# A change to a kernel

A Trainium2 kernel in Tile for eight cores. Each change is traced through the code before it is run; then its result is given, and at the end why.

## The inputs

From the reference program:

~~~python
kernel_name = 'mk_recurrent_d1_jaxref_r4_74a9dc'
~~~

The reference program's inputs, by name, type and shape, before any split over the cores:

~~~text
L0_attn_x: bfloat16 [8, 512, 256]
L0_attn_Wq: bfloat16 [256, 256]
L0_attn_bq: bfloat16 [256]
L0_attn_Wdown: bfloat16 [256, 64]
L0_attn_bdown: bfloat16 [64]
L0_attn_Wup: bfloat16 [64, 512]
L0_attn_bup: bfloat16 [512]
L0_attn_Wout: bfloat16 [256, 256]
L0_attn_bout: bfloat16 [256]
L0_ffn_W_qkv: bfloat16 [256, 768]
L0_ffn_b_qkv: bfloat16 [768]
L0_ffn_W_gate: bfloat16 [256, 8]
L0_ffn_b_gate: bfloat16 [8]
L0_ffn_W_experts: bfloat16 [8, 256, 256]
L0_ffn_b_experts: bfloat16 [8, 256]
~~~

## The kernel

This version passes the check below.

~~~python
import ml_dtypes
import numpy as np
import concourse.bass as bass
import concourse.tile as tile
from concourse import mybir
from concourse.libnrt import (
    PhysicalAddress,
    get_dma_mask_from_physical,
    logical_to_physical_core_id,
)
_N_CORES = 8
F32 = mybir.dt.float32
BF16 = mybir.dt.bfloat16
ACTF = mybir.ActivationFunctionType
ALU = mybir.AluOpType
AX = mybir.AxisListType
ENG = mybir.EngineType
T, D, H, HD, E, DL = 512, 256, 16, 16, 8, 64
NT = T // 128
NG = 4
def input_shard_spec():
    return {"L0_attn_x": (("core_a", "core_b", "hbm"), None, None)}
def _view(t, off, dims):
    b = t[:] if not isinstance(t, bass.AP) else t
    return bass.AP(b.tensor, b.offset + off, [b.ap[0], *[list(d) for d in dims]])
def _route(arm):
    base = arm.logical - arm.logical % 8
    phys = lambda r: logical_to_physical_core_id(base + r, arm.node_id_4, trn_type="TRN2")
    dst = phys(0)
    masks = [get_dma_mask_from_physical(phys(r), dst) for r in range(8)]
    return arm.logical % 8, masks, PhysicalAddress.from_phys(dst, node_id=arm.node_id_4)
def kernel(tc: tile.TileContext, ins: dict, outs: list) -> None:
    nc = tc.nc
    ins = {k: v[tuple(slice(None) for _ in v.shape)] for k, v in ins.items()}
    x_in = ins["L0_attn_x"][0]
    out = outs[0][:, :, :]
    ident_d = nc.inline_tensor(np.eye(128, dtype=np.float32).astype(ml_dtypes.bfloat16), name="ident_c")
    ind_d = nc.inline_tensor(np.repeat(np.eye(8, dtype=np.float32), 16, axis=0).astype(ml_dtypes.bfloat16), name="ind_c")
    with (
        tc.tile_pool(name="const", bufs=1) as cp,
        tc.tile_pool(name="work", bufs=2) as wp,
        tc.tile_pool(name="pp", bufs=5) as pp,
        tc.tile_pool(name="dram", bufs=1, space=bass.MemoryType.DRAM) as dp,
    ):
        recv = cp.tile([128, 8, NT, D], BF16, name="recv")
        safe = cp.tile([1, 8, 8], F32, name="safe")
        again = cp.tile([128, 8, NT * D], BF16, name="again")
        with tc.collective(
            replica_groups=[list(range(8))], shared_outs=[recv[:], safe[:], again[:]], sems=NT + 3
        ) as cc:
            with tc.manual_schedule(engines={ENG.PE, ENG.SP}):
                _body(tc, nc, ins, x_in, out, ident_d, ind_d, cp, wp, pp, dp, recv, safe, again, cc)
def _body(tc, nc, ins, x_in, out, ident_d, ind_d, cp, wp, pp, dp, recv, safe, again, cc):
    pa = tc.tile_pool(name="pa", bufs=8, space=bass.MemoryType.PSUM)
    mp = pa.__enter__()
    x_sb = cp.tile([128, NT, D], BF16, name="x_sb")
    xv = x_in.rearrange("(t p) d -> p t d", p=128)
    nc.sync.dma_start(out=x_sb[:, 0:2, :], in_=xv[:, 0:2, :])
    nc.scalar.dma_start(out=x_sb[:, 2:4, :], in_=xv[:, 2:4, :])
    ident = cp.tile([128, 128], BF16, name="ident")
    nc.sync.dma_start(out=ident[:], in_=ident_d[:, :])
    wqkv = cp.tile([128, 2, 3 * D], BF16, name="wqkv")
    wqv = ins["L0_ffn_W_qkv"].rearrange("(k p) c -> p k c", p=128)
    nc.sync.dma_start(out=wqkv[:, 0, :], in_=wqv[:, 0, :])
    nc.scalar.dma_start(out=wqkv[:, 1, :], in_=wqv[:, 1, :])
    bqkv = cp.tile([1, 3 * D], BF16, name="bqkv")
    nc.scalar.dma_start(out=bqkv[:], in_=ins["L0_ffn_b_qkv"].unsqueeze(0))
    wg = cp.tile([128, 2, E], BF16, name="wg")
    nc.sync.dma_start(out=wg[:], in_=ins["L0_ffn_W_gate"].rearrange("(k p) c -> p k c", p=128))
    bg = cp.tile([128, E], BF16, name="bg")
    nc.sync.dma_start(out=bg[:], in_=ins["L0_ffn_b_gate"].unsqueeze(0).broadcast_to([128, E]))
    wdn = cp.tile([128, 2, DL], BF16, name="wdn")
    nc.sync.dma_start(out=wdn[:], in_=ins["L0_attn_Wdown"].rearrange("(k p) c -> p k c", p=128))
    bdn = cp.tile([1, DL], BF16, name="bdn")
    nc.sync.dma_start(out=bdn[:], in_=ins["L0_attn_bdown"].unsqueeze(0))
    wup = cp.tile([128, 2 * D], BF16, name="wup")
    nc.gpsimd.memset(wup[:], 0.0)
    nc.sync.dma_start(out=wup[0:DL, :], in_=ins["L0_attn_Wup"][:, :])
    nc.sync.dma_start(out=wup[DL:DL + 1, :], in_=ins["L0_attn_bup"].unsqueeze(0))
    wq = cp.tile([128, 2, D], BF16, name="wq")
    nc.sync.dma_start(out=wq[:], in_=ins["L0_attn_Wq"].rearrange("(k p) c -> p k c", p=128))
    bqb = cp.tile([128, D], BF16, name="bqb")
    nc.sync.dma_start(out=bqb[:], in_=ins["L0_attn_bq"].unsqueeze(0).broadcast_to([128, D]))
    we = cp.tile([128, 2, E, D], BF16, name="we")
    for k in range(2):
        nc.sync.dma_start(
            out=we[:, k, :, :],
            in_=ins["L0_ffn_W_experts"][:, k * 128:(k + 1) * 128, :].rearrange("e p f -> p e f"),
        )
    be = cp.tile([128, D], BF16, name="be")
    nc.gpsimd.memset(be[:], 0.0)
    nc.sync.dma_start(out=be[0:E, :], in_=ins["L0_ffn_b_experts"][:, :])
    nc.sync.dma_start(out=be[32:33, :], in_=ins["L0_ffn_b_qkv"][2 * D:3 * D].unsqueeze(0))
    wo = cp.tile([128, 2, D], BF16, name="wo")
    nc.sync.dma_start(out=wo[:], in_=ins["L0_attn_Wout"].rearrange("(k p) c -> p k c", p=128))
    bo = cp.tile([128, D], BF16, name="bo")
    nc.sync.dma_start(out=bo[:], in_=ins["L0_attn_bout"].unsqueeze(0).broadcast_to([128, D]))
    ones = cp.tile([1, 1], BF16, name="ones")
    nc.vector.memset(ones[:], 1.0)
    rall = cp.tile([128, 2, NT, H], F32, name="rall")
    ones_p = cp.tile([128, 1], BF16, name="ones_p")
    nc.vector.memset(ones_p[:], 1.0)
    eps = cp.tile([128, 1], F32, name="eps")
    nc.vector.memset(eps[:], 1e-5)
    kbd = [cp.tile([128, T // 16, 128], BF16, name=f"kbd{i}") for i in range(2)]
    vbd = [cp.tile([128, T // 16, 128], BF16, name=f"vbd{i}") for i in range(2)]
    warm = cp.tile([128, 512], BF16, name="warm")
    nc.vector.memset(warm[:], 0.0)
    nc.vector.memset(kbd[0][:], 0.0)
    ind = cp.tile([128, 8], BF16, name="ind")
    nc.gpsimd.dma_start(out=ind[:], in_=ind_d[:, :])
    latT = cp.tile([128, T], BF16, name="latT")
    nc.gpsimd.memset(latT[DL:128, :], 0.0)
    nc.gpsimd.memset(latT[DL:DL + 1, :], 1.0)
    vF = cp.tile([128, NT, H, HD + 1], BF16, name="vF")
    nc.gpsimd.memset(vF[:, :, :, HD:HD + 1], 1.0)
    cT = cp.tile([128, T], BF16, name="cT")
    nc.gpsimd.memset(cT[:], 0.0)
    nc.gpsimd.memset(cT[32:33, :], 1.0)
    io = cp.tile([128, E], F32, name="io")
    for e in range(E):
        nc.gpsimd.memset(io[:, e:e + 1], float(e))
    for z in (vbd[0], kbd[1], vbd[1]):
        nc.gpsimd.memset(z[:], 0.0)
    wps = mp.tile([128, 512], F32, name="wps", tag="b")
    for _ in range(10):
        nc.tensor.matmul(wps[:], lhsT=warm[:, 0:128], rhs=warm[:], start=True, stop=True)
    st = cp.tile([128, NT, 6], F32, name="st")
    mv = cp.tile([128, NT, 2], F32, name="mv")
    sd = cp.tile([128, NT], F32, name="sd")
    rstd = cp.tile([128, NT], F32, name="rstd")
    xn = cp.tile([128, NT, D], BF16, name="xn")
    xnT = cp.tile([128, 2, T], BF16, name="xnT")
    nc.scalar.activation(out=sd[:, 0:1], in_=eps[:], func=ACTF.Sqrt)
    for hf in range(2):
        h2 = slice(2 * hf, 2 * hf + 2)
        for t in (2 * hf, 2 * hf + 1):
            nc.vector.bn_stats(out=st[:, t, :], in_=x_sb[:, t, :])
            nc.vector.bn_aggr(out=mv[:, t, :], in_=st[:, t, :])
        nc.scalar.activation(out=sd[:, h2], in_=mv[:, h2, 1], func=ACTF.Sqrt, bias=eps[:, 0:1])
    edum = cp.tile([128, 1], F32, name="edum")
    nc.scalar.activation(out=edum[:], in_=sd[:, 3:4], func=ACTF.Exp, scale=0.0)
    def ln(hf):
        h2 = slice(2 * hf, 2 * hf + 2)
        nc.vector.reciprocal(out=rstd[:, h2], in_=sd[:, h2])
        pt = mp.tile([128, 2, 512], BF16, name="pt", tag="b")
        for t in (2 * hf, 2 * hf + 1):
            nc.vector.tensor_scalar(
                out=xn[:, t, :], in0=x_sb[:, t, :], scalar1=mv[:, t, 0:1], scalar2=rstd[:, t:t + 1],
                op0=ALU.subtract, op1=ALU.mult,
            )
            for k in range(2):
                nc.tensor.transpose(
                    out=pt[:, k, (t % 2) * 128:(t % 2 + 1) * 128], in_=xn[:, t, k * 128:(k + 1) * 128],
                    identity=ident[:]
                )
        nc.vector.tensor_copy(out=xnT[:, :, hf * 256:hf * 256 + 256], in_=pt[:, :, 0:256])
    def head(g, j):
        o, b = divmod(g, 2)
        return 8 * b + 2 * j + o
    bF = cp.tile([128, 4], F32, name="bF")
    bd = cp.tile([DL, 1], F32, name="bd")
    def biases():
        pbq = mp.tile([128, 512], F32, name="pbq", tag="b")
        for b in range(2):
            for i in range(2):
                nc.tensor.matmul(pbq[:, 2 * b + i:2 * b + i + 1],
                                 lhsT=bqkv[0:1, i * D + 128 * b:i * D + 128 * b + 128], rhs=ones[0:1, 0:1],
                                 start=True, stop=True)
        nc.tensor.matmul(pbq[0:DL, 8:9], lhsT=bdn[0:1, :], rhs=ones[0:1, 0:1], start=True, stop=True)
        nc.vector.tensor_copy(out=bF[:], in_=pbq[:, 0:4])
        nc.vector.tensor_copy(out=bd[:], in_=pbq[0:DL, 8:9])
    qkF = [cp.tile([128, 2, T], BF16, name=f"qkF{g}") for g in range(NG)]
    def projF(b, lo, hi):
        cs = slice(lo, hi)
        for i in range(2):
            ps = mp.tile([128, 512], F32, name="ps", tag="b")
            for k in range(2):
                nc.tensor.matmul(ps[:, 0:hi - lo], lhsT=wqkv[:, k, i * D + 128 * b:i * D + 128 * b + 128],
                                 rhs=xnT[:, k, cs], start=(k == 0), stop=(k == 1))
            bias = bF[:, 2 * b + i:2 * b + i + 1]
            if i == 1:
                nc.scalar.activation(out=qkF[b][:, i, cs], in_=ps[:, 0:hi - lo], func=ACTF.Identity, bias=bias)
            else:
                nc.vector.tensor_scalar(out=qkF[b][:, i, cs], in0=ps[:, 0:hi - lo], scalar1=bias, scalar2=None,
                                        op0=ALU.add)
        if hi == T:
            nc.sync.dma_start(out=qkF[2 + b][0:112, :, :], in_=qkF[b][16:128, :, :])
    def projVF(t2):
        ps = mp.tile([128, 512], F32, name="ps", tag="b")
        for t in (2 * t2, 2 * t2 + 1):
            for k in range(2):
                nc.tensor.matmul(
                    ps[:, (t % 2) * D:(t % 2 + 1) * D], lhsT=xnT[:, k, t * 128:(t + 1) * 128],
                    rhs=wqkv[:, k, 2 * D:3 * D], start=(k == 0), stop=(k == 1),
                )
        nc.vector.tensor_copy(
            out=vF[:, 2 * t2:2 * t2 + 2, :, 0:HD], in_=ps[:].rearrange("p (t h d) -> p t h d", t=2, h=H)
        )
    moe_sb = cp.tile([128, NT, D], F32, name="moe_sb")
    s_sb = cp.tile([128, NT, D], F32, name="s_sb")
    acc = {}
    def scores(us, sc):
        for kt in range(NT):
            for i, (c, g, j) in enumerate(us):
                r = slice(32 * j, 32 * j + 16)
                nc.tensor.matmul(
                    sc[:, i, kt * 128:(kt + 1) * 128], lhsT=qkF[g][r, 1, kt * 128:(kt + 1) * 128],
                    rhs=qkF[g][r, 0, c * 128:(c + 1) * 128], start=True, stop=True,
                )
    def pvmul(u, p):
        for c, g, j in (u,):
            if c not in acc:
                acc[c] = [accp.tile([128, H, HD + 1], F32, name="accF", tag="acc"), 0]
            a = acc[c][0]
            h = head(g, j)
            for kt in range(NT):
                nc.tensor.matmul(a[:, h, :], lhsT=p[:, kt * 128:(kt + 1) * 128], rhs=vF[:, kt, h, :],
                                 start=(kt == 0), stop=(kt == NT - 1))
            acc[c][1] += 1
            if c < NT - 1:
                if acc[c][1] == H:
                    fin1(c, 0, H)
            elif acc[c][1] == H // 2:
                fin1(c, 0, H // 2)
                fin2(c, 0, H // 2)
                store(c, 0, H // 2)
            elif acc[c][1] == H:
                fin1(c, H // 2, H)
                fin2(c, H // 2, H)
                store(c, H // 2, H)
    zs = [cp.tile([128, D], F32, name=f"z{c}") for c in range(NT)]
    ys = [cp.tile([128, D], BF16, name=f"y{c}") for c in range(NT)]
    def fin1(c, h0, h1):
        with tc.high_priority():
            a = acc[c][0]
            n = h1 - h0
            rec = rall[:, 0, c, h0:h1]
            nc.vector.reciprocal(out=rec, in_=a[:, h0:h1, HD])
            nc.vector.tensor_tensor(
                out=zs[c][:, h0 * HD:h1 * HD].rearrange("p (h d) -> p h d", h=n), in0=a[:, h0:h1, 0:HD],
                in1=rec.unsqueeze(2).broadcast_to([128, n, HD]), op=ALU.mult,
            )
    def fin2(c, h0=0, h1=H):
        cs = slice(h0 * HD, h1 * HD)
        n = (h1 - h0) * HD
        z, y = zs[c][:, cs], ys[c][:, cs]
        nc.vector.tensor_tensor(out=z, in0=z, in1=moe_sb[:, c, cs], op=ALU.add)
        th = wp.tile([128, D], F32, name="th")
        nc.scalar.activation(out=th[:, 0:n], in_=z, func=ACTF.Tanh, scale=0.5)
        u = wp.tile([128, D], F32, name="u")
        nc.vector.tensor_tensor(out=u[:, 0:n], in0=z, in1=s_sb[:, c, cs], op=ALU.mult)
        w = wp.tile([128, D], F32, name="w")
        nc.vector.scalar_tensor_tensor(out=w[:, 0:n], in0=th[:, 0:n], scalar=1.0, in1=u[:, 0:n], op0=ALU.add, op1=ALU.mult)
        nc.vector.tensor_tensor(out=y, in0=w[:, 0:n], in1=x_sb[:, c, cs], op=ALU.add)
        send(c, cs)
    def sem_of(c, cs):
        return cc.sems[c + (cs.start > 0)]
    def send(c, cs):
        for arm in tc.SwitchCoreId([ENG.Pool]):
            rank, masks, dst = _route(arm)
            cc.remote_dma(
                recv[:, rank, c, cs], ys[c][:, cs], remote_sem=sem_of(c, cs), pid=dst.pnc, routing_id=dst.rid,
                dma_engine_mask=masks[rank],
            )
    def store(c, h0=0, h1=H):
        cs = slice(h0 * HD, h1 * HD)
        ov = out.rearrange("r (c p) d -> c p r d", p=128)
        for arm in tc.SwitchCoreId([ENG.Pool, ENG.SP]):
            rank, masks, dst = _route(arm)
            if rank == 0:
                cc.wait_inc(sem_of(c, cs), sum(m.bit_count() for m in masks), acquire=[recv[:, :, c, cs]])
                nc.sync.dma_start(out=ov[c][:, :, cs], in_=recv[:, :, c, cs])
    NB = T // 8
    bo2 = cp.tile([128, D], F32, name="bo2")
    qd = cp.tile([128, NT, HD, H], BF16, name="qd")
    kd = cp.tile([128, NT, HD, H], BF16, name="kd")
    vn = cp.tile([128, NT, H, HD], BF16, name="vn")
    qD = dp.tile([T, D], BF16, name="qD")
    kD = dp.tile([T, D], BF16, name="kD")
    vD = dp.tile([T, D], BF16, name="vD")
    oD = dp.tile([T, D], BF16, name="oD")
    dD = dp.tile([T, H], F32, name="dD")
    qx = [cp.tile([128, NB // 2, H], BF16, name=f"qx{i}") for i in range(2)]
    def lat(hf):
        cs = slice(hf * 256, hf * 256 + 256)
        pl = mp.tile([128, 512], F32, name="pl", tag="b")
        for k in range(2):
            nc.tensor.matmul(pl[0:DL, 0:256], lhsT=wdn[:, k, :], rhs=xnT[:, k, cs], start=(k == 0), stop=(k == 1))
        nc.vector.tensor_scalar(out=latT[0:DL, cs], in0=pl[0:DL, 0:256], scalar1=bd[:, 0:1], scalar2=None, op0=ALU.add)
    def L_proj(t):
        ts_ = slice(t * 128, (t + 1) * 128)
        pk = mp.tile([128, 512], F32, name="pk", tag="b")
        nc.tensor.matmul(pk[:], lhsT=latT[:, ts_], rhs=wup[:], start=True, stop=True)
        pkv = pk[:].rearrange("p (g d) -> p g d", g=H)
        nc.scalar.copy(out=kd[:, t, :, :], in_=pkv[:, :, 0:16].rearrange("p g d -> p d g"))
        nc.scalar.copy(out=vn[:, t, :, :], in_=pkv[:, :, 16:32])
        pq = mp.tile([128, 512], F32, name="pq", tag="b")
        for k in range(2):
            nc.tensor.matmul(pq[:, 0:D], lhsT=xnT[:, k, ts_], rhs=wq[:, k, :], start=(k == 0), stop=(k == 1))
        nc.vector.tensor_tensor(
            out=qd[:, t, :, :], in0=pq[:, 0:D].rearrange("p (h d) -> p d h", h=H),
            in1=bqb[:].rearrange("p (h d) -> p d h", h=H), op=ALU.add,
        )
    def L_shuffle(hf):
        rows, tt = slice(hf * 256, hf * 256 + 256), slice(2 * hf, 2 * hf + 2)
        n = slice(hf * (NB // 2), (hf + 1) * (NB // 2))
        for sb, dr in ((kd, kD), (qd, qD), (vn, vD)):
            nc.sync.dma_start(out=dr[rows, :].rearrange("(t p) c -> p t c", p=128),
                              in_=sb[:, tt, :, :].rearrange("p t a b -> p t (a b)"))
        for eng, dr, bd_ in ((nc.sync, kD, kbd), (nc.gpsimd, vD, vbd)):
            src = dr[rows, :].rearrange("(n t) (d g) -> t d n g", t=8, d=16)
            for t8 in range(8):
                eng.dma_start(out=bd_[hf][16 * t8:16 * t8 + 16, :, 16 * t8:16 * t8 + 16], in_=src[t8])
            if dr is kD:
                nc.sync.dma_start(out=qx[hf][:], in_=qD[rows, :].rearrange("(n t) (d h) -> (t d) n h", t=8, d=16))
    et, dn = {}, {}
    def L_scores(hf, sc):
        for n in range(NB // 2):
            nc.tensor.matmul(sc[:, 0, n * H:(n + 1) * H], lhsT=kbd[hf][:, n, :], rhs=qx[hf][:, n, :], start=True, stop=True)
    def L_exp(hf, sc):
        et[hf] = wp.tile([128, NB // 2, H], BF16, name="et")
        nc.scalar.activation(out=et[hf][:].rearrange("p n h -> p (n h)"), in_=sc[:, 0, :], func=ACTF.Exp, scale=0.25)
    def L_pv(hf, sc):
        nc.tensor.matmul(sc[0:8, 1, :], lhsT=ind[:], rhs=et[hf][:].rearrange("p n h -> p (n h)"), start=True, stop=True)
        for n in range(NB // 2):
            nc.tensor.matmul(sc[:, 0, n * H:(n + 1) * H], lhsT=vbd[hf][:, n, :], rhs=et[hf][:, n, :], start=True, stop=True)
    def L_ev(hf, sc):
        rows = slice(hf * 256, hf * 256 + 256)
        dS = wp.tile([8, NB // 2, H], F32, name="dS")
        nc.vector.tensor_copy(out=dS[:].rearrange("p n h -> p (n h)"), in_=sc[0:8, 1, :])
        oS = wp.tile([128, NB // 2, H], BF16, name="oS")
        with tc.high_priority():
            nc.vector.tensor_copy(out=oS[:].rearrange("p n h -> p (n h)"), in_=sc[:, 0, :])
        nc.sync.dma_start(out=dD[rows, :].rearrange("(n t) h -> t n h", t=8), in_=dS[:])
        nc.sync.dma_start(out=oD[rows, :].rearrange("(n t) (d h) -> (t d) n h", t=8, d=16), in_=oS[:])
        dt_ = wp.tile([128, 2, H], F32, name="dt")
        nc.sync.dma_start(out=dt_[:], in_=dD[rows, :].rearrange("(t p) h -> p t h", p=128))
        ot = wp.tile([128, 2, HD, H], BF16, name="ot")
        nc.sync.dma_start(out=ot[:].rearrange("p t d h -> p t (d h)"), in_=oD[rows, :].rearrange("(t p) c -> p t c", p=128))
        dn[hf] = [dt_, ot]
    def L_tr(hf):
        dt_, ot = dn[hf]
        rc = rall[:, 1, 2 * hf:2 * hf + 2, :]
        nc.vector.reciprocal(out=rc, in_=dt_[:])
        o = wp.tile([128, 2, H, HD], BF16, name="oL")
        po = mp.tile([128, 2, 2, 256], BF16, name="po", tag="b")
        for i in range(2):
            nc.vector.tensor_tensor(out=o[:, i, :, :].rearrange("p h d -> p d h"), in0=ot[:, i, :, :],
                                    in1=rc[:, i, :].unsqueeze(1).broadcast_to([128, HD, H]), op=ALU.mult)
            for k in range(2):
                nc.tensor.transpose(out=po[:, i, k, 0:128], in_=_view(o, i * D + k * 128, [[1, 128]]), identity=ident[:])
        oT = wp.tile([128, 2, 2, 128], BF16, name="oT")
        nc.vector.tensor_copy(out=oT[:], in_=po[:, :, :, 0:128])
        dn[hf] = oT
    def L_out(hf):
        oT = dn[hf]
        pso = mp.tile([128, 2, D], F32, name="pso", tag="b")
        for i in range(2):
            for k in range(2):
                nc.tensor.matmul(pso[:, i, :], lhsT=oT[:, i, k, :], rhs=wo[:, k, :], start=(k == 0), stop=(k == 1))
        nc.vector.scalar_tensor_tensor(
            out=s_sb[:, 2 * hf:2 * hf + 2, :], in0=pso[:], scalar=0.5,
            in1=bo2[:].unsqueeze(1).broadcast_to([128, 2, D]), op0=ALU.mult, op1=ALU.add,
        )
    def gating1():
        pg = mp.tile([128, 512], F32, name="pg", tag="b")
        for t in range(NT):
            for k in range(2):
                nc.tensor.matmul(pg[:, t * E:(t + 1) * E], lhsT=xnT[:, k, t * 128:(t + 1) * 128],
                                 rhs=wg[:, k, :], start=(k == 0), stop=(k == 1))
        lg = cp.tile([128, NT, E], F32, name="lg")
        nc.vector.tensor_tensor(
            out=lg[:], in0=pg[:, 0:NT * E].rearrange("p (t e) -> p t e", t=NT),
            in1=bg[:].unsqueeze(1).broadcast_to([128, NT, E]), op=ALU.add,
        )
        m8 = cp.tile([128, NT, E], F32, name="m8")
        i8 = cp.tile([128, NT, E], mybir.dt.uint32, name="i8")
        for t in range(NT):
            nc.vector.max(out=m8[:, t, :], in_=lg[:, t, :])
            nc.vector.max_index(out=i8[:, t, :], in_max=m8[:, t, :], in_values=lg[:, t, :])
        idx = cp.tile([128, NT, 2], F32, name="idx")
        nc.vector.tensor_copy(out=idx[:], in_=i8[:, :, 0:2])
        dl = cp.tile([128, NT, E], F32, name="dl")
        nc.vector.tensor_tensor(out=dl[:], in0=lg[:], in1=m8[:, :, 0:1].broadcast_to([128, NT, E]), op=ALU.subtract)
        eg = cp.tile([128, NT, E], F32, name="eg")
        nc.scalar.activation(out=eg[:], in_=dl[:], func=ACTF.Exp)
        sg = cp.tile([128, NT], F32, name="sg")
        nc.vector.tensor_reduce(out=sg[:], in_=eg[:], axis=AX.X, op=ALU.add)
        rg = cp.tile([128, NT], F32, name="rg")
        nc.vector.reciprocal(out=rg[:], in_=sg[:])
        mk = cp.tile([128, NT, 2, E], F32, name="mk")
        iob = io[:].unsqueeze(1).broadcast_to([128, NT, E])
        for i in range(2):
            nc.vector.tensor_tensor(out=mk[:, :, i, :], in0=iob, in1=idx[:, :, i:i + 1].broadcast_to([128, NT, E]),
                                    op=ALU.is_equal)
        nc.vector.tensor_tensor(out=mk[:, :, 0, :], in0=mk[:, :, 0, :], in1=mk[:, :, 1, :], op=ALU.add)
        nc.vector.tensor_tensor(out=eg[:], in0=eg[:], in1=rg[:].unsqueeze(2).broadcast_to([128, NT, E]), op=ALU.mult)
        cb = cp.tile([128, NT, E], BF16, name="cb")
        nc.vector.tensor_tensor(out=cb[:], in0=eg[:], in1=mk[:, :, 0, :], op=ALU.mult)
        return cb
    def gating2(cb):
        pc = mp.tile([128, 1024], BF16, name="pc", tag="b")
        for t in range(NT):
            nc.tensor.transpose(out=pc[0:E, t * 128:(t + 1) * 128], in_=cb[:, t, :], identity=ident[:])
        nc.vector.tensor_copy(out=cT[0:E, :], in_=pc[0:E, 0:T])
        cd = dp.tile([E, T], BF16, name="cd")
        nc.sync.dma_start(out=cd[:], in_=cT[0:E, :])
        for hf in range(2):
            cbc = cp.tile([128, E, 256], BF16, name=f"cbc{hf}")
            nc.sync.dma_start(
                out=cbc[:], in_=cd[:, hf * 256:hf * 256 + 256].unsqueeze(0).broadcast_to([128, E, 256])
            )
            st_moe["b", hf] = cbc
            st_moe["xs", hf] = cp.tile([128, E, 2, 256], BF16, name=f"xs{hf}")
        return cT
    st_moe = {}
    def moe_xs(hf, e0):
        cbc, xs = st_moe["b", hf], st_moe["xs", hf]
        for e in range(e0, e0 + 4):
            nc.vector.tensor_tensor(
                out=xs[:, e, :, :], in0=xnT[:, :, hf * 256:hf * 256 + 256],
                in1=cbc[:, e, :].unsqueeze(1).broadcast_to([128, 2, 256]), op=ALU.mult
            )
    def moe_mm(t, part):
        cT, xs = st_moe["c"], st_moe["xs", t // 2]
        ts_ = slice(t * 128, (t + 1) * 128)
        if part == 0:
            st_moe[t] = mp.tile([128, 512], F32, name="pm", tag="b")
            nc.tensor.matmul(st_moe[t][:, 0:D], lhsT=cT[:, ts_], rhs=be[:], start=True, stop=False)
        pm = st_moe[t]
        for i in range((0, 5, 11)[part], (5, 11, 16)[part]):
            e, k = divmod(i, 2)
            nc.tensor.matmul(pm[:, 0:D], lhsT=xs[:, e, k, (t % 2) * 128:(t % 2) * 128 + 128], rhs=we[:, k, e, :],
                             start=False, stop=(i == 15))
        if part == 2:
            nc.vector.tensor_copy(out=moe_sb[:, t, :], in_=pm[:, 0:D])
    ok1 = cp.tile([128, 2, NT, H], BF16, name="ok1")
    ok = cp.tile([128, 2 * NT * H], BF16, name="ok")
    LO, HI = 1e-25, 1e25
    def check(lo, hi):
        o1 = ok1[:].rearrange("p a t h -> p (a t h)")[:, lo:hi]
        r = rall[:].rearrange("p a t h -> p (a t h)")[:, lo:hi]
        nc.vector.tensor_scalar(out=o1, in0=r, scalar1=LO, scalar2=None, op0=ALU.is_gt)
        nc.vector.scalar_tensor_tensor(out=ok[:, lo:hi], in0=r, scalar=HI, in1=o1, op0=ALU.is_lt, op1=ALU.mult)
    def guard():
        with (
            tc.tile_pool(name="fb", bufs=2, space=bass.MemoryType.PSUM, reuse_waits="tile") as fp,
            tc.tile_pool(name="fs", bufs=1, reuse_waits="tile") as fs,
        ):
            _guard(fp, fs)
    def _guard(fp, fs):
        N = 2 * NT * H
        pf = fp.tile([128, 512], F32, name="pf", tag="s")
        nc.tensor.matmul(pf[0:1, 0:N], lhsT=ones_p[:], rhs=ok[:], start=True, stop=True)
        mine = cp.tile([1, 8], F32, name="mine")
        nc.vector.tensor_reduce(out=mine[:], in_=pf[0:1, 0:N].rearrange("p (a b) -> p a b", a=8), axis=AX.X, op=ALU.min)
        sem = cc.sems[NT + 1]
        inc = cc.remote_dma_broadcast_einops(safe[:], mine[:], remote_sem=sem, repeat="R p f -> S p R f")
        cc.wait_inc(sem, 16, acquire=[safe[:]])
        low = cp.tile([1, 1], F32, name="low")
        nc.vector.tensor_reduce(out=low[:], in_=safe[:].rearrange("p r a -> p (r a)"), axis=AX.X, op=ALU.min)
        flag = cp.tile([1, 1], mybir.dt.int32, name="flag")
        nc.vector.tensor_scalar(out=flag[:], in0=low[:], scalar1=127.5, scalar2=None, op0=ALU.is_lt)
        bad = nc.values_load(flag[0:1, 0:1], min_val=0, max_val=1)
        with tc.If(bad > 0):
            fallback(fp, fs)
    def fallback(fp, fs):
        y2 = fs.tile([128, NT, D], BF16, name="y2")
        with tc.For_i(0, NT, 1) as t:
            row = lambda a: _view(a[:, bass.ds(t, 1)], 0, [[1, D]])
            S = fs.tile([128, H, H], F32, name="S")
            oL = fs.tile([128, D], F32, name="oL2")
            for h0 in (0, 8):
                prod = fs.tile([128, 8, H, HD], F32, name="prod")
                q = _view(qd[:, bass.ds(t, 1)], h0, [[1, 8], [0, H], [H, HD]])
                k = _view(kd[:, bass.ds(t, 1)], 0, [[0, 8], [1, H], [H, HD]])
                nc.vector.tensor_tensor(out=prod[:], in0=q, in1=k, op=ALU.mult)
                nc.vector.tensor_reduce(out=S[:, h0:h0 + 8, :], in_=prod[:], axis=AX.X, op=ALU.add)
            mx = fs.tile([128, H], F32, name="mx")
            nc.vector.tensor_reduce(out=mx[:], in_=S[:], axis=AX.X, op=ALU.max)
            nc.vector.tensor_tensor(out=S[:], in0=S[:], in1=mx[:].unsqueeze(2).broadcast_to([128, H, H]),
                                    op=ALU.subtract)
            nc.scalar.activation(out=S[:], in_=S[:], func=ACTF.Exp, scale=0.25)
            nc.vector.tensor_reduce(out=mx[:], in_=S[:], axis=AX.X, op=ALU.add)
            nc.vector.reciprocal(out=mx[:], in_=mx[:])
            nc.vector.tensor_tensor(out=S[:], in0=S[:], in1=mx[:].unsqueeze(2).broadcast_to([128, H, H]),
                                    op=ALU.mult)
            for h0 in (0, 8):
                prod = fs.tile([128, 8, HD, H], F32, name="prod")
                p_ = _view(S, h0 * H, [[H, 8], [0, HD], [1, H]])
                v_ = _view(vn[:, bass.ds(t, 1)], 0, [[0, 8], [1, HD], [HD, H]])
                nc.vector.tensor_tensor(out=prod[:], in0=p_, in1=v_, op=ALU.mult)
                nc.vector.tensor_reduce(out=oL[:, h0 * HD:(h0 + 8) * HD].rearrange("p (h d) -> p h d", h=8), in_=prod[:],
                                        axis=AX.X, op=ALU.add)
            ob = fs.tile([128, D], BF16, name="ob")
            nc.vector.tensor_copy(out=ob[:], in_=oL[:])
            po = fp.tile([128, 4, 128], BF16, name="po2", tag="tr")
            for k in range(2):
                nc.tensor.transpose(out=po[:, k, :], in_=ob[:, k * 128:(k + 1) * 128], identity=ident[:])
            oT = fs.tile([128, 2, 128], BF16, name="oT2")
            nc.vector.tensor_copy(out=oT[:], in_=po[:, 0:2, :])
            ps = fp.tile([128, 512], F32, name="ps2", tag="s")
            for k in range(2):
                nc.tensor.matmul(ps[:, 0:D], lhsT=oT[:, k, :], rhs=wo[:, k, :], start=(k == 0), stop=(k == 1))
            s2 = fs.tile([128, D], F32, name="s2")
            nc.vector.scalar_tensor_tensor(out=s2[:], in0=ps[:, 0:D], scalar=0.5, in1=bo2[:], op0=ALU.mult, op1=ALU.add)
            z = fs.tile([128, D], F32, name="z2")
            qc = fs.tile([128, NG, 128], BF16, name="qc")
            for g in range(NG):
                nr = 128 if g < 2 else 112
                nc.vector.tensor_copy(out=qc[0:nr, g, :], in_=qkF[g][0:nr, 0, bass.ds(t * 128, 128)])
            for g in range(NG):
                for j in range(4):
                    h, r = head(g, j), slice(32 * j, 32 * j + 16)
                    ps = fp.tile([128, 512], F32, name="ps2", tag="s")
                    nc.tensor.matmul(ps[:], lhsT=qc[r, g, :], rhs=qkF[g][r, 1, :],
                                     start=True, stop=True)
                    m1 = fs.tile([128, 1], F32, name="m1")
                    nc.vector.tensor_reduce(out=m1[:], in_=ps[:], axis=AX.X, op=ALU.max)
                    nc.vector.tensor_scalar(out=m1[:], in0=m1[:], scalar1=-0.25, scalar2=None, op0=ALU.mult)
                    p = fs.tile([128, 512], BF16, name="p2")
                    nc.scalar.activation(out=p[:], in_=ps[:], func=ACTF.Exp, scale=0.25, bias=m1[:, 0:1])
                    tr = fp.tile([128, 4, 128], BF16, name="po2", tag="tr")
                    for kt in range(NT):
                        nc.tensor.transpose(out=tr[:, kt, :], in_=p[:, kt * 128:(kt + 1) * 128], identity=ident[:])
                    pT = fs.tile([128, 4, 128], BF16, name="pT")
                    nc.vector.tensor_copy(out=pT[:], in_=tr[:])
                    pv = fp.tile([128, 512], F32, name="pv2", tag="pv")
                    for kt in range(NT):
                        nc.tensor.matmul(pv[:, 0:HD + 1], lhsT=pT[:, kt, :], rhs=vF[:, kt, h, :],
                                         start=(kt == 0), stop=(kt == NT - 1))
                    r1 = fs.tile([128, 1], F32, name="r1")
                    nc.vector.reciprocal(out=r1[:], in_=pv[:, HD:HD + 1])
                    nc.vector.tensor_scalar(out=z[:, h * HD:(h + 1) * HD], in0=pv[:, 0:HD], scalar1=r1[:, 0:1],
                                            scalar2=None, op0=ALU.mult)
            nc.vector.tensor_tensor(out=z[:], in0=z[:], in1=row(moe_sb), op=ALU.add)
            th = fs.tile([128, D], F32, name="th2")
            nc.scalar.activation(out=th[:], in_=z[:], func=ACTF.Tanh, scale=0.5)
            nc.vector.tensor_tensor(out=z[:], in0=z[:], in1=s2[:], op=ALU.mult)
            nc.vector.scalar_tensor_tensor(out=z[:], in0=th[:], scalar=1.0, in1=z[:], op0=ALU.add, op1=ALU.mult)
            nc.vector.tensor_tensor(out=row(y2), in0=z[:], in1=row(x_sb), op=ALU.add)
        sem = cc.sems[NT + 2]
        cc.remote_dma_broadcast_einops(again[:], y2[:].rearrange("p t d -> p (t d)"), remote_sem=sem,
                                       repeat="R p f -> S p R f")
        cc.wait_inc(sem, 16, acquire=[again[:]])
        for r in range(8):
            nc.sync.dma_start(out=out[r].rearrange("(c p) d -> p c d", p=128),
                              in_=again[:, r, :].rearrange("p (c d) -> p c d", c=NT))
    for _ in range(1):
        ln(0)
        ln(1)
        biases()
        projF(0, 0, 256)
        lat(0)
        projF(0, 256, T)
        cb = gating1()
        L_proj(0)
        lat(1)
        L_proj(1)
        L_shuffle(0)
        projF(1, 0, T)
        projVF(0)
        L_proj(2)
        L_proj(3)
        projVF(1)
        st_moe["c"] = gating2(cb)
        L_shuffle(1)
    pa.__exit__(None, None, None)
    with (
        tc.tile_pool(name="sc", bufs=2, space=bass.MemoryType.PSUM, reuse_waits="tile") as scp,
        tc.tile_pool(name="acc", bufs=1, space=bass.MemoryType.PSUM, reuse_waits="tile") as accp,
        tc.tile_pool(name="misc", bufs=1, space=bass.MemoryType.PSUM, reuse_waits="tile") as mp,
    ):
        units = [(c, g, j) for c in range(NT) for g in ((0, 1, 2, 3) if c < NT - 1 else (0, 2, 1, 3)) for j in range(4)]
        groups = [units[0:2]] + [units[i:i + 3] for i in range(2, 62, 3)] + [units[62:64]]
        items = [("F", u) for u in groups]
        for pos, it in ((5, ("A", 0)), (8, ("B", 0)), (11, ("A", 1)), (14, ("B", 1))):
            items.insert(pos, it)
        bg = {}
        def at(i, *fns):
            bg.setdefault(i, []).extend(fns)
        at(0, lambda: moe_xs(0, 0))
        at(1, lambda: moe_xs(0, 4))
        at(3, lambda: moe_xs(1, 0))
        at(4, lambda: moe_xs(1, 4))
        for t, its in enumerate(((4, 5, 6), (7, 9, 10), (12, 13, 15), (18, 19, 20))):
            for part, i in enumerate(its):
                at(i, lambda t=t, part=part: moe_mm(t, part))
        at(14, lambda: nc.gpsimd.tensor_scalar(out=bo2[:], in0=bo[:], scalar1=0.5, scalar2=None, op0=ALU.mult))
        at(16, lambda: L_tr(0))
        at(17, lambda: L_out(0), lambda: fin2(0), lambda: store(0))
        at(18, lambda: fin2(1), lambda: store(1))
        at(21, lambda: L_tr(1))
        at(22, lambda: L_out(1))
        at(23, lambda: fin2(2), lambda: store(2), lambda: check(0, 48), lambda: check(64, 128))
        n = len(items)
        sct, pt = {}, {}
        def mm(i):
            kind, u = items[i]
            sct[i] = scp.tile([128, 3, T], F32, name="scores", tag="sc")
            {"F": scores, "A": L_scores, "B": L_pv}[kind](u, sct[i])
        def act(i):
            kind, u = items[i]
            if kind == "F":
                m = len(u)
                pt[i] = pp.tile([128, 3, T], BF16, name="p")
                nc.scalar.activation(out=pt[i][:, 0:m, :], in_=sct[i][:, 0:m, :], func=ACTF.Exp, scale=0.25)
            else:
                (L_exp if kind == "A" else L_ev)(u, sct[i])
        mm(0)
        pend = []
        for i in range(n):
            act(i)
            if i + 1 < n:
                mm(i + 1)
            for fn in bg.get(i, ()):
                fn()
            c0 = pend[0][0][0] if pend else None
            while pend and pend[0][0][0] == c0:
                pvmul(*pend.pop(0))
            if items[i][0] == "F":
                pend += [(u, pt[i][:, k, :]) for k, u in enumerate(items[i][1])]
        for u in pend:
            pvmul(*u)
        check(48, 64)
    guard()
~~~

## The check

Each version is built for the chip and then run in the instruction-level simulator with its race detector on. The run must end, and the outputs must be finite and agree with the reference within bounds. A version can fail by a data race, a semaphore race, a deadlock, NaN or inf, wrong values, a read of memory that it has not written, or a refusal by the build. The simulator fills memory that was never written with NaN and refuses most reads of bytes that still belong to an earlier tile. Tile gives a tile its slot at its first write; tiles of one tag take their slots in the order in which the code first writes them, while other ready work may be reordered; a deadlock over slots is found when the kernel is built.

## Change 1, to the kernel above

~~~diff
--- before.py
+++ after.py
@@ -179,13 +179,13 @@
                 nc.tensor.matmul(ps[:, 0:hi - lo], lhsT=wqkv[:, k, i * D + 128 * b:i * D + 128 * b + 128],
                                  rhs=xnT[:, k, cs], start=(k == 0), stop=(k == 1))
             bias = bF[:, 2 * b + i:2 * b + i + 1]
-            if i == 1:
+            if i == 1 or b == 1:
                 nc.scalar.activation(out=qkF[b][:, i, cs], in_=ps[:, 0:hi - lo], func=ACTF.Identity, bias=bias)
             else:
                 nc.vector.tensor_scalar(out=qkF[b][:, i, cs], in0=ps[:, 0:hi - lo], scalar1=bias, scalar2=None,
                                         op0=ALU.add)
-        if hi == T:
-            nc.sync.dma_start(out=qkF[2 + b][0:112, :, :], in_=qkF[b][16:128, :, :])
+    def shift(b):
+        nc.sync.dma_start(out=qkF[2 + b][0:112, :, :], in_=qkF[b][16:128, :, :])
     def projVF(t2):
         ps = mp.tile([128, 512], F32, name="ps", tag="b")
         for t in (2 * t2, 2 * t2 + 1):
@@ -252,7 +252,7 @@
         nc.vector.tensor_tensor(out=u[:, 0:n], in0=z, in1=s_sb[:, c, cs], op=ALU.mult)
         w = wp.tile([128, D], F32, name="w")
         nc.vector.scalar_tensor_tensor(out=w[:, 0:n], in0=th[:, 0:n], scalar=1.0, in1=u[:, 0:n], op0=ALU.add, op1=ALU.mult)
-        nc.vector.tensor_tensor(out=y, in0=w[:, 0:n], in1=x_sb[:, c, cs], op=ALU.add)
+        nc.vector.scalar_tensor_tensor(out=y, in0=w[:, 0:n], scalar=0.5, in1=x_sb[:, c, cs], op0=ALU.mult, op1=ALU.add)
         send(c, cs)
     def sem_of(c, cs):
         return cc.sems[c + (cs.start > 0)]
@@ -272,7 +272,6 @@
                 cc.wait_inc(sem_of(c, cs), sum(m.bit_count() for m in masks), acquire=[recv[:, :, c, cs]])
                 nc.sync.dma_start(out=ov[c][:, :, cs], in_=recv[:, :, c, cs])
     NB = T // 8
-    bo2 = cp.tile([128, D], F32, name="bo2")
     qd = cp.tile([128, NT, HD, H], BF16, name="qd")
     kd = cp.tile([128, NT, HD, H], BF16, name="kd")
     vn = cp.tile([128, NT, H, HD], BF16, name="vn")
@@ -302,36 +301,37 @@
             out=qd[:, t, :, :], in0=pq[:, 0:D].rearrange("p (h d) -> p d h", h=H),
             in1=bqb[:].rearrange("p (h d) -> p d h", h=H), op=ALU.add,
         )
-    def L_shuffle(hf):
+    def L_store(hf):
         rows, tt = slice(hf * 256, hf * 256 + 256), slice(2 * hf, 2 * hf + 2)
-        n = slice(hf * (NB // 2), (hf + 1) * (NB // 2))
-        for sb, dr in ((kd, kD), (qd, qD), (vn, vD)):
+        for sb, dr in ((kd, kD), (vn, vD), (qd, qD)):
             nc.sync.dma_start(out=dr[rows, :].rearrange("(t p) c -> p t c", p=128),
                               in_=sb[:, tt, :, :].rearrange("p t a b -> p t (a b)"))
-        for eng, dr, bd_ in ((nc.sync, kD, kbd), (nc.gpsimd, vD, vbd)):
-            src = dr[rows, :].rearrange("(n t) (d g) -> t d n g", t=8, d=16)
-            for t8 in range(8):
-                eng.dma_start(out=bd_[hf][16 * t8:16 * t8 + 16, :, 16 * t8:16 * t8 + 16], in_=src[t8])
-            if dr is kD:
-                nc.sync.dma_start(out=qx[hf][:], in_=qD[rows, :].rearrange("(n t) (d h) -> (t d) n h", t=8, d=16))
+    def L_bd(eng, hf, dr, bd_):
+        src = dr[hf * 256:hf * 256 + 256, :].rearrange("(n t) (d g) -> t d n g", t=8, d=16)
+        for t8 in range(8):
+            eng.dma_start(out=bd_[hf][16 * t8:16 * t8 + 16, :, 16 * t8:16 * t8 + 16], in_=src[t8])
+    def L_load(hf):
+        L_bd(nc.sync, hf, kD, kbd)
+        L_bd(nc.gpsimd, hf, vD, vbd)
+        nc.sync.dma_start(out=qx[hf][:], in_=qD[hf * 256:hf * 256 + 256, :].rearrange("(n t) (d h) -> (t d) n h", t=8, d=16))
     et, dn = {}, {}
     def L_scores(hf, sc):
         for n in range(NB // 2):
-            nc.tensor.matmul(sc[:, 0, n * H:(n + 1) * H], lhsT=kbd[hf][:, n, :], rhs=qx[hf][:, n, :], start=True, stop=True)
+            nc.tensor.matmul(sc[:, 2, n * H:(n + 1) * H], lhsT=kbd[hf][:, n, :], rhs=qx[hf][:, n, :], start=True, stop=True)
     def L_exp(hf, sc):
         et[hf] = wp.tile([128, NB // 2, H], BF16, name="et")
-        nc.scalar.activation(out=et[hf][:].rearrange("p n h -> p (n h)"), in_=sc[:, 0, :], func=ACTF.Exp, scale=0.25)
+        nc.scalar.activation(out=et[hf][:].rearrange("p n h -> p (n h)"), in_=sc[:, 2, :], func=ACTF.Exp, scale=0.25)
     def L_pv(hf, sc):
         nc.tensor.matmul(sc[0:8, 1, :], lhsT=ind[:], rhs=et[hf][:].rearrange("p n h -> p (n h)"), start=True, stop=True)
         for n in range(NB // 2):
-            nc.tensor.matmul(sc[:, 0, n * H:(n + 1) * H], lhsT=vbd[hf][:, n, :], rhs=et[hf][:, n, :], start=True, stop=True)
+            nc.tensor.matmul(sc[:, 2, n * H:(n + 1) * H], lhsT=vbd[hf][:, n, :], rhs=et[hf][:, n, :], start=True, stop=True)
     def L_ev(hf, sc):
         rows = slice(hf * 256, hf * 256 + 256)
         dS = wp.tile([8, NB // 2, H], F32, name="dS")
-        nc.vector.tensor_copy(out=dS[:].rearrange("p n h -> p (n h)"), in_=sc[0:8, 1, :])
         oS = wp.tile([128, NB // 2, H], BF16, name="oS")
         with tc.high_priority():
-            nc.vector.tensor_copy(out=oS[:].rearrange("p n h -> p (n h)"), in_=sc[:, 0, :])
+            nc.vector.tensor_copy(out=dS[:].rearrange("p n h -> p (n h)"), in_=sc[0:8, 1, :])
+            nc.vector.tensor_copy(out=oS[:].rearrange("p n h -> p (n h)"), in_=sc[:, 2, :])
         nc.sync.dma_start(out=dD[rows, :].rearrange("(n t) h -> t n h", t=8), in_=dS[:])
         nc.sync.dma_start(out=oD[rows, :].rearrange("(n t) (d h) -> (t d) n h", t=8, d=16), in_=oS[:])
         dt_ = wp.tile([128, 2, H], F32, name="dt")
@@ -359,9 +359,8 @@
         for i in range(2):
             for k in range(2):
                 nc.tensor.matmul(pso[:, i, :], lhsT=oT[:, i, k, :], rhs=wo[:, k, :], start=(k == 0), stop=(k == 1))
-        nc.vector.scalar_tensor_tensor(
-            out=s_sb[:, 2 * hf:2 * hf + 2, :], in0=pso[:], scalar=0.5,
-            in1=bo2[:].unsqueeze(1).broadcast_to([128, 2, D]), op0=ALU.mult, op1=ALU.add,
+        nc.vector.tensor_tensor(
+            out=s_sb[:, 2 * hf:2 * hf + 2, :], in0=pso[:], in1=bo[:].unsqueeze(1).broadcast_to([128, 2, D]), op=ALU.add
         )
     def gating1():
         pg = mp.tile([128, 512], F32, name="pg", tag="b")
@@ -406,14 +405,16 @@
         nc.vector.tensor_copy(out=cT[0:E, :], in_=pc[0:E, 0:T])
         cd = dp.tile([E, T], BF16, name="cd")
         nc.sync.dma_start(out=cd[:], in_=cT[0:E, :])
-        for hf in range(2):
-            cbc = cp.tile([128, E, 256], BF16, name=f"cbc{hf}")
-            nc.sync.dma_start(
-                out=cbc[:], in_=cd[:, hf * 256:hf * 256 + 256].unsqueeze(0).broadcast_to([128, E, 256])
-            )
-            st_moe["b", hf] = cbc
-            st_moe["xs", hf] = cp.tile([128, E, 2, 256], BF16, name=f"xs{hf}")
-        return cT
+        st_moe["c"] = cT
+        return cd
+    def bcast(hf):
+        cd = st_moe["cd"]
+        cbc = cp.tile([128, E, 256], BF16, name=f"cbc{hf}")
+        nc.sync.dma_start(
+            out=cbc[:], in_=cd[:, hf * 256:hf * 256 + 256].unsqueeze(0).broadcast_to([128, E, 256])
+        )
+        st_moe["b", hf] = cbc
+        st_moe["xs", hf] = cp.tile([128, E, 2, 256], BF16, name=f"xs{hf}")
     st_moe = {}
     def moe_xs(hf, e0):
         cbc, xs = st_moe["b", hf], st_moe["xs", hf]
@@ -504,7 +505,7 @@
             for k in range(2):
                 nc.tensor.matmul(ps[:, 0:D], lhsT=oT[:, k, :], rhs=wo[:, k, :], start=(k == 0), stop=(k == 1))
             s2 = fs.tile([128, D], F32, name="s2")
-            nc.vector.scalar_tensor_tensor(out=s2[:], in0=ps[:, 0:D], scalar=0.5, in1=bo2[:], op0=ALU.mult, op1=ALU.add)
+            nc.vector.tensor_tensor(out=s2[:], in0=ps[:, 0:D], in1=bo[:], op=ALU.add)
             z = fs.tile([128, D], F32, name="z2")
             qc = fs.tile([128, NG, 128], BF16, name="qc")
             for g in range(NG):
@@ -539,7 +540,7 @@
             nc.scalar.activation(out=th[:], in_=z[:], func=ACTF.Tanh, scale=0.5)
             nc.vector.tensor_tensor(out=z[:], in0=z[:], in1=s2[:], op=ALU.mult)
             nc.vector.scalar_tensor_tensor(out=z[:], in0=th[:], scalar=1.0, in1=z[:], op0=ALU.add, op1=ALU.mult)
-            nc.vector.tensor_tensor(out=row(y2), in0=z[:], in1=row(x_sb), op=ALU.add)
+            nc.vector.scalar_tensor_tensor(out=row(y2), in0=z[:], scalar=0.5, in1=row(x_sb), op0=ALU.mult, op1=ALU.add)
         sem = cc.sems[NT + 2]
         cc.remote_dma_broadcast_einops(again[:], y2[:].rearrange("p t d -> p (t d)"), remote_sem=sem,
                                        repeat="R p f -> S p R f")
@@ -547,25 +548,26 @@
         for r in range(8):
             nc.sync.dma_start(out=out[r].rearrange("(c p) d -> p c d", p=128),
                               in_=again[:, r, :].rearrange("p (c d) -> p c d", c=NT))
-    for _ in range(1):
-        ln(0)
-        ln(1)
-        biases()
-        projF(0, 0, 256)
-        lat(0)
-        projF(0, 256, T)
-        cb = gating1()
-        L_proj(0)
-        lat(1)
-        L_proj(1)
-        L_shuffle(0)
-        projF(1, 0, T)
-        projVF(0)
-        L_proj(2)
-        L_proj(3)
-        projVF(1)
-        st_moe["c"] = gating2(cb)
-        L_shuffle(1)
+    ln(0)
+    ln(1)
+    biases()
+    projF(0, 0, 256)
+    lat(0)
+    projF(0, 256, T)
+    shift(0)
+    lat(1)
+    projF(1, 0, T)
+    shift(1)
+    L_proj(0)
+    L_proj(1)
+    L_store(0)
+    L_load(0)
+    cb = gating1()
+    L_proj(2)
+    L_proj(3)
+    L_store(1)
+    projVF(0)
+    projVF(1)
     pa.__exit__(None, None, None)
     with (
         tc.tile_pool(name="sc", bufs=2, space=bass.MemoryType.PSUM, reuse_waits="tile") as scp,
@@ -573,41 +575,57 @@
         tc.tile_pool(name="misc", bufs=1, space=bass.MemoryType.PSUM, reuse_waits="tile") as mp,
     ):
         units = [(c, g, j) for c in range(NT) for g in ((0, 1, 2, 3) if c < NT - 1 else (0, 2, 1, 3)) for j in range(4)]
-        groups = [units[0:2]] + [units[i:i + 3] for i in range(2, 62, 3)] + [units[62:64]]
-        items = [("F", u) for u in groups]
-        for pos, it in ((5, ("A", 0)), (8, ("B", 0)), (11, ("A", 1)), (14, ("B", 1))):
-            items.insert(pos, it)
+        SIZES = {0: 2, 6: ("A", 0), 8: ("B", 0), 11: ("A", 1), 13: ("B", 1)}
+        items, k = [], 0
+        while k < len(units):
+            w = SIZES.get(len(items), 3)
+            L, m = (w, 2 if w[0] == "A" else 1) if isinstance(w, tuple) else (None, w)
+            items.append((units[k:k + m], L))
+            k += m
         bg = {}
         def at(i, *fns):
             bg.setdefault(i, []).extend(fns)
-        at(0, lambda: moe_xs(0, 0))
-        at(1, lambda: moe_xs(0, 4))
-        at(3, lambda: moe_xs(1, 0))
-        at(4, lambda: moe_xs(1, 4))
-        for t, its in enumerate(((4, 5, 6), (7, 9, 10), (12, 13, 15), (18, 19, 20))):
+        def gate2():
+            st_moe["cd"] = gating2(cb)
+            bcast(0)
+            L_load(1)
+            bcast(1)
+        def filler(k):
+            f = mp.tile([128, 512], F32, name="fil", tag="b")
+            for _ in range(k):
+                nc.tensor.matmul(f[:], lhsT=warm[:, 0:128], rhs=warm[:], start=True, stop=True)
+        at(0, gate2)
+        for i in range(1, 7):
+            at(i, lambda: filler(2))
+        at(4, lambda: moe_xs(0, 0))
+        at(5, lambda: moe_xs(0, 4))
+        at(7, lambda: moe_xs(1, 0))
+        at(8, lambda: moe_xs(1, 4))
+        for t, its in enumerate(((7, 8, 9), (10, 11, 12), (13, 14, 15), (18, 19, 20))):
             for part, i in enumerate(its):
                 at(i, lambda t=t, part=part: moe_mm(t, part))
-        at(14, lambda: nc.gpsimd.tensor_scalar(out=bo2[:], in0=bo[:], scalar1=0.5, scalar2=None, op0=ALU.mult))
         at(16, lambda: L_tr(0))
         at(17, lambda: L_out(0), lambda: fin2(0), lambda: store(0))
         at(18, lambda: fin2(1), lambda: store(1))
         at(21, lambda: L_tr(1))
-        at(22, lambda: L_out(1))
-        at(23, lambda: fin2(2), lambda: store(2), lambda: check(0, 48), lambda: check(64, 128))
+        at(22, lambda: L_out(1), lambda: fin2(2), lambda: store(2), lambda: check(0, 48), lambda: check(64, 128))
         n = len(items)
         sct, pt = {}, {}
         def mm(i):
-            kind, u = items[i]
+            us, L = items[i]
             sct[i] = scp.tile([128, 3, T], F32, name="scores", tag="sc")
-            {"F": scores, "A": L_scores, "B": L_pv}[kind](u, sct[i])
+            scores(us, sct[i])
+            if L:
+                {"A": L_scores, "B": L_pv}[L[0]](L[1], sct[i])
         def act(i):
-            kind, u = items[i]
-            if kind == "F":
-                m = len(u)
-                pt[i] = pp.tile([128, 3, T], BF16, name="p")
-                nc.scalar.activation(out=pt[i][:, 0:m, :], in_=sct[i][:, 0:m, :], func=ACTF.Exp, scale=0.25)
-            else:
-                (L_exp if kind == "A" else L_ev)(u, sct[i])
+            us, L = items[i]
+            m = len(us)
+            pt[i] = pp.tile([128, 3, T], BF16, name="p")
+            if L and L[0] == "B":
+                L_ev(L[1], sct[i])
+            nc.scalar.activation(out=pt[i][:, 0:m, :], in_=sct[i][:, 0:m, :], func=ACTF.Exp, scale=0.25)
+            if L and L[0] == "A":
+                L_exp(L[1], sct[i])
         mm(0)
         pend = []
         for i in range(n):
@@ -619,8 +637,7 @@
             c0 = pend[0][0][0] if pend else None
             while pend and pend[0][0][0] == c0:
                 pvmul(*pend.pop(0))
-            if items[i][0] == "F":
-                pend += [(u, pt[i][:, k, :]) for k, u in enumerate(items[i][1])]
+            pend += [(u, pt[i][:, k, :]) for k, u in enumerate(items[i][0])]
         for u in pend:
             pvmul(*u)
         check(48, 64)
~~~

### Trace

1. Hunks in order.
 - `projF`: the b=1 Q bias moves to ScalarE, and the shift DMA becomes `shift(b)`.
 - `fin2`: y becomes 0.5*w + x. `bo2` is dropped, and `L_out` and the fallback add `bo`.
 - `L_shuffle` splits into `L_store`, `L_bd` and `L_load`.
 - Latent scores and PV move from plane 0 to plane 2 of the `sc` tile, and `dS` joins the high-priority block.
 - `gating2` returns `cd`, and `bcast(hf)` is new.
 - The prologue is reordered, and `gate2` and `filler` enter the main loop on `misc` tag "b".
 - Item packing is rebuilt through `SIZES`, the `at(...)` positions shift, and `act`/`mm` handle mixed items.

2. Is the arithmetic preserved? Before, s = 0.5*pso + 0.5*bo, w = (th+1)*z*s and y = w + x. Now s = pso + bo and y = 0.5*w + x, which is the same value. The fallback changes the same way in `s2` and `row(y2)`. `L_out` takes one PSUM input (`pso`) and one SBUF input (`bo`), both from partition 0; the PSUM page of the Trainium skill allows a VectorE instruction one PSUM tensor input. No `bo2` use remains.

3. Who writes `qkF[2]` and `qkF[3]`? `shift(0)` follows both halves of `projF(0, ...)`, and `shift(1)` follows `projF(1, 0, T)`. Rows 0:112 come from 16:128, and j=3 reads rows 96:112. All of them are written.

4. `L_store(0)` then `L_load(0)`: kD, vD and qD rows 0:256 are written from t=0,1, after `L_proj(0)` and `L_proj(1)`. `L_load(1)` runs in `gate2`, after `L_store(1)` in the prologue, and its first reader is item 11. DRAM tiles come from pool `dp`, so these dependencies are tracked.

5. Names. Nested functions read `mp` at call time, so `gating2` called at item 0 takes the `misc` pool. `bg` is rebound to `{}` only after `gating1` has run. `k`, `w`, `L` and `m` in the body do not feed any nested function, since each has its own. `st_moe["c"]` and `st_moe["cd"]` are set at item 0. `bcast` sets "b" and "xs", and `moe_xs` first reads them at item 4.

6. PSUM: `sc` takes 2 x 3 banks, `acc` one (16*17*4 = 1088 B) and `misc` one, which makes 8. The order in `misc` is pc (item 0), fil (1 to 6), pm0 (7-9), pm1 (10-12), pm2 (13-15), po (16), pso (17), pm3 (18-20), po (21), pso (22). No two lifetimes interleave in code order, so one slot serves. `fil` has no reader, and its two matmuls only overwrite the bank on one engine.

7. Item packing by hand, giving the units of each item:
 - 0: 0-1; 1: 2-4; 2: 5-7; 3: 8-10; 4: 11-13; 5: 14-16.
 - 6 (A0): 17-18; 7: 19-21; 8 (B0): 22; 9: 23-25; 10: 26-28.
 - 11 (A1): 29-30; 12: 31-33; 13 (B1): 34; 14: 35-37; 15: 38-40.
 - 16: 41-43; 17: 44-46; 18: 47-49; 19: 50-52; 20: 53-55; 21: 56-58; 22: 59-61; 23: 62-63.

 So n = 24, and the highest `at` index is 22, so no callback is lost.

8. Planes. An A item holds two units in planes 0 and 1, with the latent part in plane 2. A B item holds one unit in plane 0, the denominators in plane 1 and PV in plane 2. `act` reads `0:m` for the exponentials plus `sc[:, 2, :]` or the two L planes. Each plane read has been written. `et[0]` is written by act(6) and read by mm(8), emitted in iteration 7. That holds.

9. When do the per-chunk finishers run? In iteration i the code does act(i), mm(i+1), the callbacks, and then `pvmul` on the earlier items of chunk c0. Chunk 0 ends at unit 15 (item 5), consumed in iteration 6. Chunk 1 ends at unit 31 (item 12), consumed in 13. Chunk 2 ends at unit 47 (item 18), consumed in 19. fin2(0), fin2(1) and fin2(2) sit at 17, 18 and 22, all later. `check(0, 48)` at 22 follows fin1(2), and `check(64, 128)` follows `L_tr(1)` at 21.

10. Chunk 3 has no callback; its finish is triggered inside `pvmul` by `elif acc[c][1] == H // 2`. Is everything that `fin2(3, 0, 8)` reads written by then? In iteration 19, c0 = 2, so only unit 47 is popped, and 48 and 49 stay. Iteration 20 pops 48-52, so the count is 5. Iteration 21 pops 53, 54 and 55, and the count is 8. So `fin1(3, 0, 8)` and `fin2(3, 0, 8)` are issued in iteration 21.

11. `fin2` reads `moe_sb[:, 3, 0:128]`, written by part 2 of `moe_mm(3, ...)` at item 20; that is fine. It also reads `s_sb[:, c, cs]`, that is `s_sb[:, 3, 0:128]`, in `in1=s_sb[:, c, cs], op=ALU.mult`. The only writer of `s_sb[:, 2:4, :]` is `L_out(1)`, placed by `at(22, lambda: L_out(1), ...)`. Iteration 21's callbacks contain only `L_tr(1)`. The read therefore comes one iteration before the write in code order.

12. Could tracking turn this round? A read traced before a write becomes a write-after-read edge, so `L_out(1)` waits for the read. `L_out(0)` at 17 wrote only `s_sb[:, 0:2, :]`, and no memset of `s_sb` exists. The tile is in `const` with one slot, so slice 3 is never-written memory. In the version before, unit 55 was in item 22 and consumed in iteration 23, after `L_out(1)` at 22; the shorter item list removed that margin.

13. Does anything fail sooner? `store(3, 0, 8)` is now queued on SP before `store(2)`. On rank 0 it waits for sends that Pool issues without depending on that SP store, so no cycle appears. `pp` with 5 slots holds p tiles for at most a few iterations. `rstd`, `cT` and `latT` are unchanged.

14. Weighing: the read of `s_sb[:, 3, 0:128]` before its writer is certain on every schedule and on every core. It gives NaN-filled bytes to `u`, which would then spread into `y3` and the output. The first event is the read of memory never written; NaN in the output is its consequence. The forecast is a failure as an uninitialised read, with NaN as the nearest alternative label.

Verdict before the run: it reads memory that it has not written, or goes out of bounds (chance of passing: 3 in 100).

### Result

The version read memory that it had not written, or went out of bounds.

~~~text
concourse.bass_interp.WorkerFailure: Worker process crashed during simulation: 1 (exit code 1), 2 (exit code 1), 3 (exit code 1), 4 (exit code 1), 5 (exit code 1), 6 (exit code 1), 7 (exit code 1), 8 (exit code 1)
Worker 1 raised RuntimeError: Attempt to read data for sbuf tensor s_sb_226 (id: 52) accessed memory that's uninitialized
(The other workers' errors are in this exception's `raised`, and on stderr.)
~~~

## Trying a fix

Steps 10 to 12 already find this. The message's tensor `s_sb_226` is `s_sb`: `fin2(3, 0, 8)` reads slice 3 in iteration 21, while its only writer, `L_out(1)`, is a callback of iteration 22. The writer has to come one iteration earlier, directly after `L_tr(1)`.

~~~diff
--- before.py
+++ after.py
@@ -608,6 +608,6 @@
         at(17, lambda: L_out(0), lambda: fin2(0), lambda: store(0))
         at(18, lambda: fin2(1), lambda: store(1))
-        at(21, lambda: L_tr(1))
-        at(22, lambda: L_out(1), lambda: fin2(2), lambda: store(2), lambda: check(0, 48), lambda: check(64, 128))
+        at(21, lambda: L_tr(1), lambda: L_out(1))
+        at(22, lambda: fin2(2), lambda: store(2), lambda: check(0, 48), lambda: check(64, 128))
         n = len(items)
         sct, pt = {}, {}
~~~

Callbacks of iteration 21 run before its `pvmul` calls, so `L_out(1)` writes `s_sb[:, 2:4, :]` before unit 55 triggers `fin2`. The `misc` slot still serves `pm` (20), `po`, then `pso`: the copy into `oT` frees `po` and feeds the matmuls, so no cycle arises. PSUM stays at 8 banks. `fin2(2)` still follows the writer. The remaining risk is a second fault in the rebuilt schedule that the early stop hid. Chance of passing: 89 in 100.

The patched version passed the check.

The run confirms that running `L_out(1)` before iteration 21's `pvmul` calls cures the fault, and that no second failure lay behind it; the patched version was not run on a chip. It gives up the separation of `L_tr(1)` from `L_out(1)`: on PE, iteration 21's `pvmul` matmuls and `mm(23)` no longer come between them. Deferring `fin2(3, 0, 8)` and its store until after `L_out(1)` at 22 would be another place to mend.

## Why change 1 failed

The deciding rule is code order: Tile orders by traced accesses, so a write traced after a read waits for that read and cannot feed it. Before the change unit 55 sat in item 22 and was popped in iteration 23, which put the writer first.

A chip would be harmed (not run): `u` would take whatever bytes SBUF held, on every core, for columns 0:128 of chunk 3, and `check` looks only at `rall`.

The trace in hindsight. Steps 10 and 11 decided it, and both hold. The failing run settles that the read stops the simulator itself, before any NaN reaches an output, as step 14 ranked it. The patched version passed with the race detector on, which agrees with step 4's ordering through the DRAM tiles. The trace named no second fault, and none appeared.

To carry over. When a software-pipelined loop is repacked into fewer items, recount the iteration in which each count-triggered consumer, such as `acc[c][1] == H // 2`, now fires, and compare it with the fixed `at(...)` index of every producer it reads.
